# A change to a kernel

A Trainium2 kernel in Tile. Each change is traced through the code before it is run; then its result is given, and at the end why.

## The kernel

This version passes the check below.

~~~python
from contextlib import ExitStack
import concourse.bass as bass
import concourse.tile as tile
from concourse import mybir
from concourse._compat import with_exitstack
from concourse.masks import make_identity
F32 = mybir.dt.float32
BF16 = mybir.dt.bfloat16
AF = mybir.ActivationFunctionType
ALU = mybir.AluOpType
AX = mybir.AxisListType
PSUM = bass.MemoryType.PSUM
P = 128
MASKED = -1.0e30
LN_EPS = 1e-5
@with_exitstack
def kernel_body(
    ctx: ExitStack,
    tc: tile.TileContext,
    x: bass.AP,
    w_dq: bass.AP,
    w_dq_t: bass.AP,
    w_uq: bass.AP,
    w_uq_t: bass.AP,
    w_dkv_t: bass.AP,
    w_uk: bass.AP,
    w_uv: bass.AP,
    w_o_t: bass.AP,
    wqkv: bass.AP,
    q_scale: bass.AP,
    k_scale: bass.AP,
    wo: bass.AP,
    w1: bass.AP,
    w2: bass.AP,
    b2: bass.AP,
    cols: bass.AP,
    rot: bass.AP,
    out: bass.AP,
):
    nc = tc.nc
    B, T, C = x.shape
    NB = T // P
    L = wqkv.shape[0]
    INNER = wo.shape[1]
    DH = q_scale.shape[1]
    H = INNER // DH
    HID = w2.shape[1]
    NHC = (HID + P - 1) // P
    hsz = [min(P, HID - c * P) for c in range(NHC)]
    WIN = 64
    KW = P + WIN
    QL = w_dq.shape[0]
    KVL = w_uk.shape[1]
    MH = 16
    MD = C // MH
    MSCALE = float(MD) ** -0.5
    const = ctx.enter_context(tc.tile_pool(name="const", bufs=1))
    wk = ctx.enter_context(tc.tile_pool(name="wk", bufs=2))
    wk3 = ctx.enter_context(tc.tile_pool(name="wk3", bufs=3))
    pT_pool = ctx.enter_context(tc.tile_pool(name="pT_pool", bufs=4))
    sm = ctx.enter_context(tc.tile_pool(name="sm", bufs=4))
    ps_s = ctx.enter_context(tc.tile_pool(name="ps_s", bufs=2, space=PSUM))
    ps_tr = ctx.enter_context(tc.tile_pool(name="ps_tr", bufs=2, space=PSUM))
    ps_mm = ctx.enter_context(tc.tile_pool(name="ps_mm", bufs=2, space=PSUM))
    def tr_bank(name):
        return ps_tr.tile([P, 512], F32, tag="tr", name=name)
    def mm_bank(name):
        return ps_mm.tile([P, 512], F32, tag="mm", name=name)
    X = const.tile([P, B, NB, C], F32, name="X")
    Y = const.tile([P, B, NB, C], F32, name="Y")
    for b in range(B):
        nc.sync.dma_start(out=X[:, b], in_=x[b].rearrange("(n p) c -> p n c", p=P))
    def load(shape, src, name, eng):
        t = const.tile(shape, F32, name=name)
        eng.dma_start(out=t, in_=src)
        return t
    rot_sb = wk.tile([P, 4, NB, DH], F32, tag="sq", name="rot_sb")
    nc.scalar.dma_start(out=rot_sb, in_=rot)
    qk_sc = const.tile([P, L, 2, DH], F32, name="qk_sc")
    for l in range(L):
        nc.scalar.dma_start(out=qk_sc[:, l, 0], in_=q_scale[l].partition_broadcast(P))
        nc.scalar.dma_start(out=qk_sc[:, l, 1], in_=k_scale[l].partition_broadcast(P))
    wqkv_sb, wo_sb, w1_sb, w2_sb, b2_sb = [], [], [], [], []
    cols_sb = None
    for l in range(L):
        wqkv_sb.append(load([P, 3 * INNER], wqkv[l], f"wqkv{l}", nc.scalar))
        if cols_sb is None:
            cols_sb = load([P, cols.shape[1]], cols, "cols_sb", nc.scalar)
        wo_sb.append(
            load([P, INNER // P, C], wo[l].rearrange("(n p) c -> p n c", p=P), f"wo{l}", nc.scalar)
        )
        w1_sb.append(load([P, 2 * HID], w1[l], f"w1{l}", nc.scalar))
        t = const.tile([P, NHC, C], F32, name=f"w2{l}")
        for c in range(NHC):
            nc.scalar.dma_start(out=t[: hsz[c], c], in_=w2[l, c * P : c * P + hsz[c], :])
        w2_sb.append(t)
        b2_sb.append(load([P, C], b2[l].partition_broadcast(P), f"b2{l}", nc.scalar))
    wdq_sb = load([QL, C], w_dq, "wdq_sb", nc.scalar)
    wdqT_sb = load([C, QL], w_dq_t, "wdqT_sb", nc.scalar)
    wuq_sb = load([C, QL], w_uq, "wuq_sb", nc.scalar)
    wuqT_sb = load([QL, C], w_uq_t, "wuqT_sb", nc.scalar)
    wdkvT_sb = load([C, KVL], w_dkv_t, "wdkvT_sb", nc.scalar)
    wuk_sb = load([C, KVL], w_uk, "wuk_sb", nc.scalar)
    wuv_sb = load([C, KVL], w_uv, "wuv_sb", nc.scalar)
    woT_sb = load([C, C], w_o_t, "woT_sb", nc.scalar)
    NCOL = 2 * NHC + 2
    def b1_col(l, half, c):
        k = l * NCOL + half * NHC + c
        return cols_sb[: hsz[c], k : k + 1]
    def ln_col(l, k):
        k = l * NCOL + 2 * NHC + k
        return cols_sb[:, k : k + 1]
    ident = const.tile([P, P], F32, name="ident")
    make_identity(nc, ident)
    ident16 = const.tile([P, P], BF16, name="ident16")
    nc.gpsimd.tensor_copy(ident16, ident)
    band = const.tile([P, 2, KW], BF16, name="band")
    nc.gpsimd.memset(band, 0.0)
    nc.gpsimd.affine_select(
        out=band, in_=band, pattern=[[0, 2], [1, KW]], compare_op=ALU.is_ge,
        fill=MASKED, base=0, channel_multiplier=-1,
    )
    nc.gpsimd.affine_select(
        out=band, in_=band, pattern=[[0, 2], [-1, KW]], compare_op=ALU.is_ge,
        fill=MASKED, base=WIN, channel_multiplier=1,
    )
    causal = const.tile([P, P], BF16, name="causal")
    nc.gpsimd.memset(causal, 0.0)
    nc.gpsimd.affine_select(
        out=causal, in_=causal, pattern=[[-1, P]], compare_op=ALU.is_ge,
        fill=MASKED, base=0, channel_multiplier=1,
    )
    neghalf = const.tile([P, 2 * H], F32, name="neghalf")
    nc.gpsimd.memset(neghalf, -0.5)
    hmask = const.tile([P, 4], F32, name="hmask")
    nc.vector.tensor_reduce(
        hmask,
        ident.rearrange("p (g j d) -> p j g d", j=4, d=MD),
        AX.XY,
        ALU.add,
    )
    NPT = 3
    prob = []
    for k in range(NPT):
        t = const.tile([P, 4, 2 * P], F32, name=f"prob{k}")
        nc.gpsimd.memset(t[:, :, 0:WIN], 0.0)
        prob.append(t)
    tabs = []
    HD = DH // 2
    for l in range(L):
        t = const.tile([P, 4, NB, DH], F32, name=f"tab{l}")
        for s in range(2):
            g = qk_sc[:, l, s]
            nc.vector.tensor_mul(
                t[:, 2 * s], rot_sb[:, 2 * s], g.unsqueeze(1).to_broadcast([P, NB, DH])
            )
            for lo, fr in ((0, HD), (HD, 0)):
                nc.vector.tensor_mul(
                    t[:, 2 * s + 1, :, lo : lo + HD],
                    rot_sb[:, 2 * s + 1, :, lo : lo + HD],
                    g[:, fr : fr + HD].unsqueeze(1).to_broadcast([P, NB, HD]),
                )
        tabs.append(t)
    def ln_stats(src, name):
        st = sm.tile([P, NB, 6], F32, tag="st", name=f"st_{name}")
        mv = sm.tile([P, NB, 2], F32, tag="mv", name=f"mv_{name}")
        rs = sm.tile([P, NB], F32, tag="rs", name=f"rs_{name}")
        for i in range(NB):
            nc.vector.bn_stats(st[:, i], src[:, i])
            nc.vector.bn_aggr(mv[:, i], st[:, i])
        nc.vector.tensor_scalar(rs, mv[:, :, 1], LN_EPS, None, ALU.add)
        nc.gpsimd.tensor_tensor(rs, rs, neghalf[:, :NB], ALU.pow)
        return mv, rs
    def ln_apply(dst, src, name):
        mv, rs = ln_stats(src, name)
        for i in range(NB):
            nc.vector.tensor_scalar(
                dst[:, i], src[:, i], mv[:, i, 0:1], rs[:, i : i + 1], ALU.subtract, ALU.mult
            )
    def transpose_blocks(src, name):
        tp = tr_bank(f"tp_{name}")
        for i in range(NB):
            nc.tensor.transpose(tp[:, i * P : (i + 1) * P], src[:, i], ident)
        return tp
    state = {"prob": 0}
    def la_shift(l, b, tagname):
        n = f"{tagname}_{l}_{b}"
        tp = transpose_blocks(Y[:, b], n)
        hT = wk.tile([P, T], F32, tag="hT", name=f"hT_{n}")
        half = C // 2
        nc.vector.tensor_copy(hT[:half, :], tp[:half, :])
        nc.gpsimd.memset(hT[half:, 0:1], 0.0)
        nc.scalar.copy(hT[half:, 1:T], tp[half:, 0 : T - 1])
        kT = wk.tile([P, INNER // P, T], F32, tag="kT", name=f"kT_{n}")
        V = wk.tile([P, NB, INNER], F32, tag="V", name=f"V_{n}")
        return hT, kT, V
    def la_qkv(l, b, i, seq, tagname):
        n = f"{tagname}_{l}_{b}_{i}"
        hT, kT, V = seq
        lhsT = hT[:, i * P : (i + 1) * P]
        sq = wk.tile([P, 2, INNER], F32, tag="sq", name=f"sq_{n}")
        qk = wk3.tile([P, 2, INNER], F32, tag="qk", name=f"qk_{n}")
        for s in range(2):
            ps = mm_bank(f"qk{s}_{n}")
            nc.tensor.matmul(
                ps, lhsT=lhsT, rhs=wqkv_sb[l][:, s * INNER : (s + 1) * INNER], start=True, stop=True
            )
            nc.scalar.activation(sq[:, s], ps, AF.Square)
            psv = ps.rearrange("p (h d) -> p h d", d=DH)
            c1 = wk.tile([P, H, DH], F32, tag="c1", name=f"c1{s}_{n}")
            s1 = wk.tile([P, H, DH], F32, tag="s1", name=f"s1{s}_{n}")
            nc.vector.tensor_mul(
                c1, psv, tabs[l][:, 2 * s, i].unsqueeze(1).to_broadcast([P, H, DH])
            )
            for lo, fr in ((0, HD), (HD, 0)):
                nc.vector.tensor_mul(
                    s1[:, :, lo : lo + HD],
                    psv[:, :, fr : fr + HD],
                    tabs[l][:, 2 * s + 1, i, lo : lo + HD].unsqueeze(1).to_broadcast([P, H, HD]),
                )
            nc.gpsimd.tensor_add(
                qk[:, s].rearrange("p (h d) -> p h d", d=DH), c1, s1
            )
        ps = mm_bank(f"v_{n}")
        nc.tensor.matmul(ps, lhsT=lhsT, rhs=wqkv_sb[l][:, 2 * INNER :], start=True, stop=True)
        nc.scalar.copy(V[:, i], ps)
        rn = sm.tile([P, 2 * H], F32, tag="rn", name=f"rn_{n}")
        nc.vector.tensor_reduce(rn, sq.rearrange("p s (h d) -> p (s h) d", d=DH), AX.X, ALU.add)
        nc.vector.tensor_scalar(rn, rn, 1e-24, None, ALU.max)
        nc.gpsimd.tensor_tensor(rn, rn, neghalf, ALU.pow)
        qs = sm.tile([P, H], F32, tag="qs", name=f"qs_{n}")
        nc.gpsimd.tensor_scalar(qs, rn[:, :H], 8.0, None, ALU.mult)
        kv = qk[:, 1].rearrange("p (h d) -> p h d", d=DH)
        nc.gpsimd.tensor_mul(kv, kv, rn[:, H:].unsqueeze(2).to_broadcast([P, H, DH]))
        return qk, qs
    def la_transpose(l, b, i, seq, qk, tagname):
        n = f"{tagname}_{l}_{b}_{i}"
        qT = wk.tile([P, INNER // P, P], F32, tag="qT", name=f"qT_{n}")
        kT = seq[1]
        for s, d in ((0, qT), (1, kT[:, :, i * P : (i + 1) * P])):
            tp = tr_bank(f"qkt{s}_{n}")
            for pr in range(INNER // P):
                nc.tensor.transpose(
                    tp[:, pr * P : (pr + 1) * P], qk[:, s, pr * P : (pr + 1) * P], ident
                )
            tv = tp.rearrange("p (r t) -> p r t", t=P)
            if s == 0:
                nc.scalar.copy(d, tv)
            else:
                nc.vector.tensor_copy(d, tv)
        return qT
    def la_scores(l, b, i, gg, seq, qT, qs, sums, tagname):
        n = f"{tagname}_{l}_{b}_{i}_{gg}"
        kT = seq[1]
        W = KW if i else P
        k0 = i * P - WIN if i else 0
        sc = ps_s.tile([P, 2, 512], F32, tag="sc", name=f"sc_{n}")
        sv = sc[:, :, : 2 * W].rearrange("p r (u w) -> p r u w", u=2)
        for r in range(2):
            nc.tensor.matmul(
                sv[:, r], lhsT=ident16, rhs=band[:, :, KW - W :], start=True, stop=False
            )
        for u in range(2):
            for r in range(2):
                rows = slice(r * DH, (r + 1) * DH)
                nc.tensor.matmul(
                    sv[:, r, u],
                    lhsT=qT[rows, 2 * gg + u],
                    rhs=kT[rows, 2 * gg + u, k0 : k0 + W],
                    start=False,
                    stop=(u == 1),
                )
        nm = sm.tile([P, 2, 2], F32, tag="nm", name=f"nm_{n}")
        nc.vector.tensor_reduce(nm, sv, AX.X, ALU.max, negate=True)
        qg = qs[:, 4 * gg : 4 * gg + 4].rearrange("p (u r) -> p r u", r=2)
        nc.vector.tensor_mul(nm, nm, qg)
        pr = prob[state["prob"] % NPT]
        state["prob"] += 1
        for u in range(2):
            for r in range(2):
                h = 4 * gg + 2 * u + r
                nc.scalar.activation(
                    pr[:, 2 * u + r, 2 * P - W :],
                    sv[:, r, u],
                    AF.Exp,
                    bias=nm[:, r, u : u + 1],
                    scale=qs[:, h : h + 1],
                    accum_out=sums[:, h : h + 1],
                )
        return pr
    def la_prob_t(l, b, i, gg, pr, tagname):
        n = f"{tagname}_{l}_{b}_{i}_{gg}"
        chunks = (0, 1) if i else (1,)
        nch = len(chunks)
        per = 4 // nch
        blocks = {}
        for q4 in range(4 // per):
            tp = tr_bank(f"pt_{n}_{q4}")
            tv = tp.rearrange("p (e c t) -> p e c t", c=nch, t=P)
            for e in range(per):
                for ci, c in enumerate(chunks):
                    nc.tensor.transpose(
                        tv[:, e, ci], pr[:, q4 * per + e, c * P : (c + 1) * P], ident
                    )
            pT = pT_pool.tile([P, 512], F32, tag="pT", name=f"pT_{n}_{q4}")
            if q4 == 1:
                nc.scalar.copy(pT, tp)
            else:
                nc.vector.tensor_copy(pT, tp)
            pv = pT.rearrange("p (e c t) -> p e c t", c=nch, t=P)
            for e in range(per):
                for ci, c in enumerate(chunks):
                    blocks[4 * gg + q4 * per + e, c] = pv[:, e, ci]
        return blocks
    def la_values(i, seq, blocks, o):
        V = seq[2]
        for (h, c), pT in blocks.items():
            nc.tensor.matmul(
                o[:, h * DH : (h + 1) * DH],
                lhsT=pT,
                rhs=V[:, i - 1 + c, h * DH : (h + 1) * DH],
                start=(c == 0 or i == 0),
                stop=(c == 1),
            )
    def la_normalise(l, b, i, o, sums, tagname):
        n = f"{tagname}_{l}_{b}_{i}"
        rs = sm.tile([P, H], F32, tag="rso", name=f"rso_{n}")
        nc.vector.reciprocal(rs, sums)
        on = wk.tile([P, INNER], F32, tag="on", name=f"on_{n}")
        nc.vector.tensor_mul(
            on.rearrange("p (h d) -> p h d", d=DH),
            o.rearrange("p (h d) -> p h d", d=DH),
            rs.unsqueeze(2).to_broadcast([P, H, DH]),
        )
        return on
    def la_project(l, b, i, on, tagname):
        n = f"{tagname}_{l}_{b}_{i}"
        tp = tr_bank(f"ot_{n}")
        for pr in range(INNER // P):
            nc.tensor.transpose(
                tp[:, pr * P : (pr + 1) * P], on[:, pr * P : (pr + 1) * P], ident
            )
        oT = wk.tile([P, INNER // P, P], F32, tag="oT", name=f"oT_{n}")
        nc.scalar.copy(oT.rearrange("p r t -> p (r t)"), tp)
        return oT
    def la_residual(l, b, i, oT, tagname):
        pw = mm_bank(f"wo_{tagname}_{l}_{b}_{i}")
        for pr in range(INNER // P):
            nc.tensor.matmul(
                pw[:, :C], lhsT=oT[:, pr], rhs=wo_sb[l][:, pr],
                start=(pr == 0), stop=(pr == INNER // P - 1),
            )
        nc.vector.tensor_add(Y[:, b, i], Y[:, b, i], pw[:, :C])
    def local_attention(l, tagname):
        blocks = [(b, i) for b in range(B) for i in range(NB)]
        NG = H // 4
        steps = [(k, gg) for k in range(len(blocks)) for gg in range(NG)]
        seqs, qk, qs, qT, sums, prs, pTs, outs = {}, {}, {}, {}, {}, {}, {}, {}
        def begin(k):
            if k < len(blocks):
                b, i = blocks[k]
                if i == 0:
                    seqs[b] = la_shift(l, b, tagname)
                qk[k], qs[k] = la_qkv(l, b, i, seqs[b], tagname)
        def turn(k):
            if k < len(blocks):
                b, i = blocks[k]
                qT[k] = la_transpose(l, b, i, seqs[b], qk.pop(k), tagname)
        def scores(s):
            if s < len(steps):
                k, gg = steps[s]
                b, i = blocks[k]
                if gg == 0:
                    sums[k] = sm.tile([P, H], F32, tag="sums", name=f"sums_{tagname}_{l}_{b}_{i}")
                prs[s] = la_scores(l, b, i, gg, seqs[b], qT[k], qs[k], sums[k], tagname)
        def values(s):
            if s < 0:
                return
            k, gg = steps[s]
            b, i = blocks[k]
            if gg == 0:
                outs[k] = mm_bank(f"o_{tagname}_{l}_{b}_{i}")
            la_values(i, seqs[b], pTs.pop(s), outs[k])
            if gg == NG - 1:
                outs[k] = la_normalise(l, b, i, outs[k], sums.pop(k), tagname)
        def project(k):
            if k >= 0:
                outs[k] = la_project(l, *blocks[k], outs[k], tagname)
        def residual(k):
            if k >= 0:
                la_residual(l, *blocks[k], outs.pop(k), tagname)
        begin(0)
        turn(0)
        begin(1)
        scores(0)
        for s, (k, gg) in enumerate(steps):
            scores(s + 1)
            if gg == 0:
                begin(k + 2)
            pTs[s] = la_prob_t(l, *blocks[k], gg, prs.pop(s), tagname)
            if gg == NG - 1:
                residual(k - 1)
            if gg == 0:
                turn(k + 1)
            values(s - 1)
            if gg == NG - 2:
                project(k - 1)
        values(len(steps) - 1)
        project(len(blocks) - 1)
        residual(len(blocks) - 1)
    def ff_norm(l, b, tagname):
        n = f"{tagname}_{l}_{b}"
        half = C // 2
        hs = wk.tile([P, NB, C], F32, tag="hs", name=f"hs_{n}")
        nc.gpsimd.tensor_copy(hs[:, :, :half], Y[:, b, :, :half])
        nc.sync.dma_start(out=hs[1:P, :, half:], in_=Y[0 : P - 1, b, :, half:])
        nc.sync.dma_start(out=hs[0:1, 1:NB, half:], in_=Y[P - 1 : P, b, 0 : NB - 1, half:])
        nc.gpsimd.memset(hs[0:1, 0, half:], 0.0)
        nc.gpsimd.tensor_add(
            Y[:, b], Y[:, b], b2_sb[l].unsqueeze(1).to_broadcast([P, NB, C])
        )
        hn = wk.tile([P, NB, C], F32, tag="hn", name=f"hn_{n}")
        ln_apply(hn, hs, f"ff_{n}")
        return hn
    def feed_forward(l, b, hn, tagname):
        n = f"{tagname}_{l}_{b}"
        tp = transpose_blocks(hn, f"ff_{n}")
        hT = wk.tile([P, T], F32, tag="hT", name=f"fT_{n}")
        nc.scalar.activation(hT, tp, AF.Identity, scale=ln_col(l, 0), bias=ln_col(l, 1))
        u = wk.tile([P, NHC, T], F32, tag="V", name=f"u_{n}")
        for c in range(NHC):
            hc = hsz[c]
            pg = mm_bank(f"pg_{n}_{c}")
            nc.tensor.matmul(
                pg[:hc, :], lhsT=w1_sb[l][:, HID + c * P : HID + c * P + hc], rhs=hT,
                start=True, stop=True,
            )
            pa = mm_bank(f"pa_{n}_{c}")
            nc.tensor.matmul(
                pa[:hc, :], lhsT=w1_sb[l][:, c * P : c * P + hc], rhs=hT, start=True, stop=True
            )
            ge = wk.tile([P, T], F32, tag="ge", name=f"ge_{n}_{c}")
            nc.scalar.activation(ge[:hc], pg[:hc, :], AF.Gelu, bias=b1_col(l, 1, c))
            nc.vector.scalar_tensor_tensor(
                u[:hc, c], pa[:hc, :], b1_col(l, 0, c), ge[:hc], ALU.add, ALU.mult
            )
        po = tr_bank(f"po_{n}")
        for i in range(NB):
            for c in range(NHC):
                nc.tensor.matmul(
                    po[:, i * C : (i + 1) * C],
                    lhsT=u[: hsz[c], c, i * P : (i + 1) * P],
                    rhs=w2_sb[l][: hsz[c], c],
                    start=(c == 0),
                    stop=(c == NHC - 1),
                )
        nc.vector.tensor_add(Y[:, b], Y[:, b], po.rearrange("p (n c) -> p n c", c=C))
    def ffn(tagname, last):
        for b in range(B):
            ln_apply(Y[:, b], X[:, b], f"in_{tagname}_{b}")
        for l in range(L):
            local_attention(l, tagname)
            hn = {0: ff_norm(l, 0, tagname)}
            for b in range(B):
                if b + 1 < B:
                    hn[b + 1] = ff_norm(l, b + 1, tagname)
                feed_forward(l, b, hn.pop(b), tagname)
        for b in range(B):
            dst = X[:, b]
            if last:
                dst = wk.tile([P, NB, C], F32, tag="on", name=f"res_{b}")
            nc.vector.scalar_tensor_tensor(dst, Y[:, b], 0.5, X[:, b], ALU.mult, ALU.add)
            if last:
                nc.sync.dma_start(out=out[b].rearrange("(n p) c -> p n c", p=P), in_=dst)
    def latent_weights():
        pa = mm_bank("pa_lat")
        nc.tensor.matmul(pa[:QL, :KVL], lhsT=wuq_sb, rhs=wuk_sb, start=True, stop=True)
        a = const.tile([QL, KVL], F32, name="a_lat")
        nc.vector.tensor_copy(a, pa[:QL, :KVL])
        pk = mm_bank("pk_lat")
        nc.tensor.matmul(pk[:KVL, :C], lhsT=a, rhs=wdq_sb, start=True, stop=True)
        keff = const.tile([KVL, C], F32, name="keff")
        nc.vector.tensor_copy(keff, pk[:KVL, :C])
        pv = mm_bank("pv_lat")
        nc.tensor.matmul(pv[:KVL, :C], lhsT=wuv_sb, rhs=woT_sb, start=True, stop=True)
        veff = const.tile([KVL, C], F32, name="veff")
        nc.vector.tensor_copy(veff, pv[:KVL, :C])
        return keff, veff
    def latent_project(b, keff, veff):
        xn = wk.tile([P, NB, C], F32, tag="c1", name=f"xn_{b}")
        ln_apply(xn, X[:, b], f"lat_{b}")
        tp = transpose_blocks(xn, f"lat_{b}")
        xT = wk.tile([P, T], F32, tag="hT", name=f"xT_{b}")
        nc.scalar.copy(xT, tp)
        def product(lhsT, rhs, m, name):
            ps = mm_bank(name)
            nc.tensor.matmul(ps[:m, :], lhsT=lhsT, rhs=rhs, start=True, stop=True)
            return ps[:m, :]
        dq = wk.tile([QL, T], F32, tag="s1", name=f"dq_{b}")
        nc.scalar.copy(dq, product(wdqT_sb, xT, QL, f"pdq_{b}"))
        ckv = wk.tile([KVL, T], F32, tag="on", name=f"ckv_{b}")
        nc.vector.tensor_copy(ckv, product(wdkvT_sb, xT, KVL, f"pckv_{b}"))
        qm = wk.tile([P, 4, T], F32, tag="kT", name=f"qm_{b}")
        pq = product(wuqT_sb, dq, C, f"pq_{b}")
        for j in range(4):
            if j % 2:
                nc.scalar.activation(qm[:, j], pq, AF.Copy, scale=hmask[:, j : j + 1])
            else:
                nc.vector.tensor_scalar(qm[:, j], pq, hmask[:, j : j + 1], None, ALU.mult)
        kT = wk.tile([P, T], F32, tag="oT", name=f"kl_{b}")
        nc.scalar.copy(kT, product(keff, ckv, C, f"pk_{b}"))
        pv = mm_bank(f"pv_{b}")
        for i in range(NB):
            nc.tensor.matmul(
                pv[:, i * C : (i + 1) * C], lhsT=ckv[:, i * P : (i + 1) * P], rhs=veff,
                start=True, stop=True,
            )
        vl = wk.tile([P, NB, C], F32, tag="sq", name=f"vl_{b}")
        nc.vector.tensor_copy(vl.rearrange("p n c -> p (n c)"), pv)
        return qm, kT, vl
    def latent_scores(b, i, g0, j0, per, qm, kT, sums):
        n = f"l_{b}_{i}_{g0}_{j0}"
        W = (i + 1) * P
        sc = ps_s.tile([P, 2, 512], F32, tag="sc", name=f"sc_{n}")
        sv = sc[:, :, : per * W].rearrange("p r (u w) -> p r u w", w=W)
        for u in range(per):
            for r in range(2):
                rows = slice((g0 + r) * 32, (g0 + r + 1) * 32)
                nc.tensor.matmul(
                    sv[:, r, u],
                    lhsT=qm[rows, j0 + u, i * P : (i + 1) * P],
                    rhs=kT[rows, :W],
                    start=True,
                    stop=False,
                )
            for r in range(2):
                nc.tensor.matmul(
                    sv[:, r, u, i * P :], lhsT=ident16, rhs=causal, start=False, stop=True
                )
        nm = sm.tile([P, 2, per], F32, tag="nm", name=f"nm_{n}")
        nc.vector.tensor_reduce(nm, sv, AX.X, ALU.max, negate=True)
        nc.vector.tensor_scalar(nm, nm, MSCALE, None, ALU.mult)
        pr = wk3.tile([P, 2, 512], F32, tag="qk", name=f"pl_{n}")
        pv = pr[:, :, : per * W].rearrange("p r (u w) -> p r u w", w=W)
        for u in range(per):
            for r in range(2):
                h = 4 * (g0 + r) + j0 + u
                nc.scalar.activation(
                    pv[:, r, u], sv[:, r, u], AF.Exp,
                    bias=nm[:, r, u : u + 1], scale=MSCALE, accum_out=sums[:, h : h + 1],
                )
        return pv
    def latent_prob_t(b, i, g0, j0, per, pv):
        n = f"l_{b}_{i}_{g0}_{j0}"
        W = (i + 1) * P
        blocks = []
        for r in range(2):
            tp = tr_bank(f"pt_{n}_{r}")
            for u in range(per):
                for c in range(i + 1):
                    at = (u * (i + 1) + c) * P
                    nc.tensor.transpose(
                        tp[:, at : at + P], pv[:, r, u, c * P : (c + 1) * P], ident
                    )
            pT = pT_pool.tile([P, 512], F32, tag="pT", name=f"pT_{n}_{r}")
            if r == 0:
                nc.vector.tensor_copy(pT[:, : per * W], tp[:, : per * W])
            else:
                nc.scalar.copy(pT[:, : per * W], tp[:, : per * W])
            for u in range(per):
                for c in range(i + 1):
                    at = (u * (i + 1) + c) * P
                    blocks.append((4 * (g0 + r) + j0 + u, c, pT[:, at : at + P]))
        return blocks
    def latent_values(i, blocks, vl, o):
        for h, c, pT in blocks:
            nc.tensor.matmul(
                o[:, h * MD : (h + 1) * MD],
                lhsT=pT,
                rhs=vl[:, c, h * MD : (h + 1) * MD],
                start=(c == 0),
                stop=(c == i),
            )
    def latent_attention():
        keff, veff = latent_weights()
        proj = {0: latent_project(0, keff, veff)}
        steps = []
        for b in range(B):
            for i in range(NB):
                per = max(1, 4 // (1 << i))
                part = [(g0, j0, per) for g0 in (0, 2) for j0 in range(0, 4, per)]
                steps += [(b, i, k == 0, k == len(part) - 1, *p) for k, p in enumerate(part)]
        sums, outs, prs, pTs = {}, {}, {}, {}
        def scores(s):
            if s < len(steps):
                b, i, first, _, *part = steps[s]
                if first:
                    if i == NB - 1 and b + 1 < B:
                        proj[b + 1] = latent_project(b + 1, keff, veff)
                    sums[b, i] = sm.tile([P, MH], F32, tag="lsum", name=f"lsum_{b}_{i}")
                qm, kT, _ = proj[b]
                prs[s] = latent_scores(b, i, *part, qm, kT, sums[b, i])
        def values(s):
            if s < 0:
                return
            b, i, first, last, *_ = steps[s]
            if first:
                outs[b, i] = mm_bank(f"lo_{b}_{i}")
            o = outs[b, i]
            latent_values(i, pTs.pop(s), proj[b][2], o)
            if last:
                rs = sm.tile([P, MH], F32, tag="lrs", name=f"lrs_{b}_{i}")
                nc.vector.reciprocal(rs, sums[b, i])
                on = wk.tile([P, C], F32, tag="lon", name=f"lon_{b}_{i}")
                nc.vector.tensor_mul(
                    on.rearrange("p (h d) -> p h d", d=MD),
                    o[:, :C].rearrange("p (h d) -> p h d", d=MD),
                    rs.unsqueeze(2).to_broadcast([P, MH, MD]),
                )
                nc.gpsimd.tensor_add(X[:, b, i], X[:, b, i], on)
        scores(0)
        for s, (b, i, _, _, *part) in enumerate(steps):
            scores(s + 1)
            pTs[s] = latent_prob_t(b, i, *part, prs.pop(s))
            values(s - 1)
        values(len(steps) - 1)
    ffn("f0", last=False)
    latent_attention()
    ffn("f1", last=True)
def _rotary(T, D, window):
    import numpy as np
    half = np.arange(0, D, 2, dtype=np.float32)
    inv = (np.float32(1.0) / np.float32(10000.0) ** (half / np.float32(D))).astype(np.float32)
    t = np.arange(T, dtype=np.float32)
    fr = t[:, None] * inv[None, :]
    base = (half + np.float32(0.4 * D)) / np.float32(1.4 * D)
    power = (t - np.float32(T // 2)) / np.float32(window // 2)
    sc = base[None, :].astype(np.float64) ** power[:, None].astype(np.float64)
    cos, sin = np.cos(fr.astype(np.float64)), np.sin(fr.astype(np.float64))
    tab = np.stack(
        [
            np.concatenate([cos, cos], -1) * np.concatenate([sc, sc], -1),
            np.concatenate([-sin, sin], -1) * np.concatenate([sc, sc], -1),
            np.concatenate([cos, cos], -1) / np.concatenate([sc, sc], -1),
            np.concatenate([-sin, sin], -1) / np.concatenate([sc, sc], -1),
        ]
    ).astype(np.float32)
    return np.ascontiguousarray(tab.reshape(4, T // 128, 128, D).transpose(2, 0, 1, 3))
def _columns(ln_g, ln_b, b1):
    import numpy as np
    cols = []
    for l in range(b1.shape[0]):
        hid = b1.shape[1] // 2
        for half in range(2):
            v = b1[l, half * hid : (half + 1) * hid]
            for c in range(0, hid, 128):
                col = np.zeros(128, b1.dtype)
                col[: min(128, hid - c)] = v[c : c + 128]
                cols.append(col)
        cols += [ln_g[l], ln_b[l]]
    return np.ascontiguousarray(np.stack(cols, axis=1))
def kernel(**inputs):
    import numpy as _np
    import concourse.bacc as _bacc
    import concourse.tile as _tile
    from concourse import mybir as _mybir
    from concourse.bass_utils import run_bass_kernel_spmd as _run
    a = {k: _np.asarray(v) for k, v in inputs.items()}
    x = a["L0_attn_x"]
    laid = {
        "x": x,
        "w_dq": a["L0_attn_W_dq"],
        "w_dq_t": a["L0_attn_W_dq"].T,
        "w_uq": a["L0_attn_W_uq"],
        "w_uq_t": a["L0_attn_W_uq"].T,
        "w_dkv_t": a["L0_attn_W_dkv"].T,
        "w_uk": a["L0_attn_W_uk"],
        "w_uv": a["L0_attn_W_uv"],
        "w_o_t": a["L0_attn_W_o"].T,
        "wqkv": a["L0_ffn_wqkv"],
        "q_scale": a["L0_ffn_q_scale"],
        "k_scale": a["L0_ffn_k_scale"],
        "wo": a["L0_ffn_wo"],
        "w1": a["L0_ffn_w1"],
        "w2": a["L0_ffn_w2"],
        "b2": a["L0_ffn_b2"],
        "cols": _columns(a["L0_ffn_ln_g"], a["L0_ffn_ln_b"], a["L0_ffn_b1"]),
        "rot": _rotary(x.shape[1], a["L0_ffn_q_scale"].shape[1], 64),
    }
    nc = _bacc.Bacc("TRN2", target_bir_lowering=False, num_devices=1)
    arrays, args = {}, []
    for name, v in laid.items():
        v = _np.ascontiguousarray(v)
        arrays[f"in_{name}_dram"] = v
        args.append(
            nc.dram_tensor(
                f"in_{name}_dram", v.shape, _mybir.dt.from_np(v.dtype), kind="ExternalInput"
            ).ap()
        )
    args.append(nc.dram_tensor("out_0_dram", x.shape, F32, kind="ExternalOutput").ap())
    with _tile.TileContext(nc) as tc:
        kernel_body(tc, *args)
    r = _run(nc, [arrays], core_ids=[0])
    return r.results[0]["out_0_dram"]
~~~

## The check

Each version is built for the chip and then run in the instruction-level simulator with its race detector on. The run must end, and the outputs must be finite and agree with the reference within bounds. A version can fail by a data race, a semaphore race, a deadlock, NaN or inf, wrong values, a read of memory that it has not written, or a refusal by the build. The simulator fills memory that was never written with NaN and refuses most reads of bytes that still belong to an earlier tile. Tile gives a tile its slot at its first write; tiles of one tag take their slots in the order in which the code first writes them, while other ready work may be reordered; a deadlock over slots is found when the kernel is built. The race detector takes semaphore waits and drains, with what follows from them, as order. Queue order serves between TensorE's matmuls and transposes, except in the row-tile case below; on another engine it does not order a compute instruction's write after an earlier compute instruction's read, whatever the distance. It also counts as data races, when nothing orders them, two engines on one PSUM bank and 32-partition quadrant, reads included; two matmuls from different row tiles of one tiling mode into one bank and quadrant; and two Pool instructions in which different Q7 cores both read or both write the same 16 partitions, the cores being counted from each operand's start partition. A wait on an engine's compute instruction covers its earlier compute instructions. Most reads of SBUF or PSUM bytes last written under another tensor's name are refused, padding included.

## Change 1, to the kernel above

~~~diff
--- before.py
+++ after.py
@@ -1,4 +1,4 @@
-from contextlib import ExitStack
+from contextlib import ExitStack, contextmanager
 import concourse.bass as bass
 import concourse.tile as tile
 from concourse import mybir
@@ -13,16 +13,19 @@
 P = 128
 MASKED = -1.0e30
 LN_EPS = 1e-5
+class PartPool:
+    pool = None
+    def tile(self, *args, **kw):
+        return self.pool.tile(*args, **kw)
 @with_exitstack
 def kernel_body(
     ctx: ExitStack,
     tc: tile.TileContext,
     x: bass.AP,
     w_dq: bass.AP,
-    w_dq_t: bass.AP,
     w_uq: bass.AP,
     w_uq_t: bass.AP,
-    w_dkv_t: bass.AP,
+    w_dkv: bass.AP,
     w_uk: bass.AP,
     w_uv: bass.AP,
     w_o_t: bass.AP,
@@ -55,17 +58,27 @@
     MD = C // MH
     MSCALE = float(MD) ** -0.5
     const = ctx.enter_context(tc.tile_pool(name="const", bufs=1))
-    wk = ctx.enter_context(tc.tile_pool(name="wk", bufs=2))
-    wk3 = ctx.enter_context(tc.tile_pool(name="wk3", bufs=3))
-    pT_pool = ctx.enter_context(tc.tile_pool(name="pT_pool", bufs=4))
     sm = ctx.enter_context(tc.tile_pool(name="sm", bufs=4))
-    ps_s = ctx.enter_context(tc.tile_pool(name="ps_s", bufs=2, space=PSUM))
-    ps_tr = ctx.enter_context(tc.tile_pool(name="ps_tr", bufs=2, space=PSUM))
-    ps_mm = ctx.enter_context(tc.tile_pool(name="ps_mm", bufs=2, space=PSUM))
+    wk, wk3, pT_pool, lw, lp, lc = (PartPool() for _ in range(6))
+    psum = {}
+    @contextmanager
+    def part(work, **bufs):
+        with ExitStack() as stack:
+            for k, n in bufs.items():
+                psum[k] = stack.enter_context(
+                    tc.tile_pool(name=f"ps_{k}", bufs=n, space=PSUM)
+                )
+            for name, pool, n in work:
+                pool.pool = stack.enter_context(tc.tile_pool(name=name, bufs=n))
+            yield
+    WORK_F = [("wk", wk, 2), ("wk3", wk3, 3), ("pT_pool", pT_pool, 4), ("prob", lc, 1)]
+    WORK_L = [("lw", lw, 2), ("lp", lp, 4), ("lc", lc, 1)]
     def tr_bank(name):
-        return ps_tr.tile([P, 512], F32, tag="tr", name=name)
+        return psum["tr"].tile([P, 512], F32, tag="tr", name=name)
     def mm_bank(name):
-        return ps_mm.tile([P, 512], F32, tag="mm", name=name)
+        return psum["mm"].tile([P, 512], F32, tag="mm", name=name)
+    def pair_banks(name):
+        return psum["s"].tile([P, 2, 512], F32, tag="sc", name=name)
     X = const.tile([P, B, NB, C], F32, name="X")
     Y = const.tile([P, B, NB, C], F32, name="Y")
     for b in range(B):
@@ -74,7 +87,7 @@
         t = const.tile(shape, F32, name=name)
         eng.dma_start(out=t, in_=src)
         return t
-    rot_sb = wk.tile([P, 4, NB, DH], F32, tag="sq", name="rot_sb")
+    rot_sb = const.tile([P, 4, NB, DH], F32, name="rot_sb")
     nc.scalar.dma_start(out=rot_sb, in_=rot)
     qk_sc = const.tile([P, L, 2, DH], F32, name="qk_sc")
     for l in range(L):
@@ -96,10 +109,9 @@
         w2_sb.append(t)
         b2_sb.append(load([P, C], b2[l].partition_broadcast(P), f"b2{l}", nc.scalar))
     wdq_sb = load([QL, C], w_dq, "wdq_sb", nc.scalar)
-    wdqT_sb = load([C, QL], w_dq_t, "wdqT_sb", nc.scalar)
     wuq_sb = load([C, QL], w_uq, "wuq_sb", nc.scalar)
     wuqT_sb = load([QL, C], w_uq_t, "wuqT_sb", nc.scalar)
-    wdkvT_sb = load([C, KVL], w_dkv_t, "wdkvT_sb", nc.scalar)
+    wdkv_sb = load([KVL, C], w_dkv, "wdkv_sb", nc.scalar)
     wuk_sb = load([C, KVL], w_uk, "wuk_sb", nc.scalar)
     wuv_sb = load([C, KVL], w_uv, "wuv_sb", nc.scalar)
     woT_sb = load([C, C], w_o_t, "woT_sb", nc.scalar)
@@ -124,27 +136,14 @@
         out=band, in_=band, pattern=[[0, 2], [-1, KW]], compare_op=ALU.is_ge,
         fill=MASKED, base=WIN, channel_multiplier=1,
     )
-    causal = const.tile([P, P], BF16, name="causal")
+    causal = const.tile([P, 4, P], BF16, name="causal")
     nc.gpsimd.memset(causal, 0.0)
     nc.gpsimd.affine_select(
-        out=causal, in_=causal, pattern=[[-1, P]], compare_op=ALU.is_ge,
+        out=causal, in_=causal, pattern=[[0, 4], [-1, P]], compare_op=ALU.is_ge,
         fill=MASKED, base=0, channel_multiplier=1,
     )
     neghalf = const.tile([P, 2 * H], F32, name="neghalf")
     nc.gpsimd.memset(neghalf, -0.5)
-    hmask = const.tile([P, 4], F32, name="hmask")
-    nc.vector.tensor_reduce(
-        hmask,
-        ident.rearrange("p (g j d) -> p j g d", j=4, d=MD),
-        AX.XY,
-        ALU.add,
-    )
-    NPT = 3
-    prob = []
-    for k in range(NPT):
-        t = const.tile([P, 4, 2 * P], F32, name=f"prob{k}")
-        nc.gpsimd.memset(t[:, :, 0:WIN], 0.0)
-        prob.append(t)
     tabs = []
     HD = DH // 2
     for l in range(L):
@@ -183,6 +182,14 @@
             nc.tensor.transpose(tp[:, i * P : (i + 1) * P], src[:, i], ident)
         return tp
     state = {"prob": 0}
+    NPT = 3
+    prob = []
+    def clear_probabilities():
+        prob.clear()
+        for k in range(NPT):
+            t = lc.tile([P, 4, 2 * P], F32, tag=f"prob{k}", name=f"prob{k}")
+            nc.gpsimd.memset(t[:, :, 0:WIN], 0.0)
+            prob.append(t)
     def la_shift(l, b, tagname):
         n = f"{tagname}_{l}_{b}"
         tp = transpose_blocks(Y[:, b], n)
@@ -254,7 +261,7 @@
         kT = seq[1]
         W = KW if i else P
         k0 = i * P - WIN if i else 0
-        sc = ps_s.tile([P, 2, 512], F32, tag="sc", name=f"sc_{n}")
+        sc = pair_banks(f"sc_{n}")
         sv = sc[:, :, : 2 * W].rearrange("p r (u w) -> p r u w", u=2)
         for r in range(2):
             nc.tensor.matmul(
@@ -456,6 +463,7 @@
                 )
         nc.vector.tensor_add(Y[:, b], Y[:, b], po.rearrange("p (n c) -> p n c", c=C))
     def ffn(tagname, last):
+        clear_probabilities()
         for b in range(B):
             ln_apply(Y[:, b], X[:, b], f"in_{tagname}_{b}")
         for l in range(L):
@@ -485,148 +493,187 @@
         nc.tensor.matmul(pv[:KVL, :C], lhsT=wuv_sb, rhs=woT_sb, start=True, stop=True)
         veff = const.tile([KVL, C], F32, name="veff")
         nc.vector.tensor_copy(veff, pv[:KVL, :C])
-        return keff, veff
-    def latent_project(b, keff, veff):
-        xn = wk.tile([P, NB, C], F32, tag="c1", name=f"xn_{b}")
+        full = []
+        for name, lhsT, rhs in (
+            ("wq", wdq_sb, wuqT_sb), ("wk", wdkv_sb, keff), ("wv", wdkv_sb, veff)
+        ):
+            ps = mm_bank(f"ps_{name}")
+            nc.tensor.matmul(ps[:C, :C], lhsT=lhsT, rhs=rhs, start=True, stop=True)
+            w = const.tile([C, C], F32, name=f"full_{name}")
+            nc.vector.tensor_copy(w, ps[:C, :C])
+            full.append(w)
+        return full
+    def latent_project(b, full):
+        wq, wk_, wv = full
+        xn = lw.tile([P, NB, C], F32, tag="c1", name=f"xn_{b}")
         ln_apply(xn, X[:, b], f"lat_{b}")
-        tp = transpose_blocks(xn, f"lat_{b}")
-        xT = wk.tile([P, T], F32, tag="hT", name=f"xT_{b}")
+        tp = mm_bank(f"tp_lat_{b}")
+        for i in range(NB):
+            nc.tensor.transpose(tp[:, i * P : (i + 1) * P], xn[:, i], ident)
+        xT = lw.tile([P, T], F32, tag="hT", name=f"xT_{b}")
         nc.scalar.copy(xT, tp)
-        def product(lhsT, rhs, m, name):
-            ps = mm_bank(name)
-            nc.tensor.matmul(ps[:m, :], lhsT=lhsT, rhs=rhs, start=True, stop=True)
-            return ps[:m, :]
-        dq = wk.tile([QL, T], F32, tag="s1", name=f"dq_{b}")
-        nc.scalar.copy(dq, product(wdqT_sb, xT, QL, f"pdq_{b}"))
-        ckv = wk.tile([KVL, T], F32, tag="on", name=f"ckv_{b}")
-        nc.vector.tensor_copy(ckv, product(wdkvT_sb, xT, KVL, f"pckv_{b}"))
-        qm = wk.tile([P, 4, T], F32, tag="kT", name=f"qm_{b}")
-        pq = product(wuqT_sb, dq, C, f"pq_{b}")
-        for j in range(4):
-            if j % 2:
-                nc.scalar.activation(qm[:, j], pq, AF.Copy, scale=hmask[:, j : j + 1])
-            else:
-                nc.vector.tensor_scalar(qm[:, j], pq, hmask[:, j : j + 1], None, ALU.mult)
-        kT = wk.tile([P, T], F32, tag="oT", name=f"kl_{b}")
-        nc.scalar.copy(kT, product(keff, ckv, C, f"pk_{b}"))
+        qp, kp, vp = (t[b % 2] for t in (q_heads, k_heads, v_heads))
+        for name, w, dst, tag in (("q", wq, qp, "on"), ("k", wk_, kp, "oT")):
+            ps = mm_bank(f"p{name}_{b}")
+            nc.tensor.matmul(ps, lhsT=w, rhs=xT, start=True, stop=True)
+            flat = lw.tile([P, T], F32, tag=tag, name=f"{name}l_{b}")
+            nc.vector.tensor_copy(flat, ps)
+            for d in range(MD):
+                nc.sync.dma_start(out=dst[d::32], in_=flat[d::MD])
         pv = mm_bank(f"pv_{b}")
         for i in range(NB):
             nc.tensor.matmul(
-                pv[:, i * C : (i + 1) * C], lhsT=ckv[:, i * P : (i + 1) * P], rhs=veff,
+                pv[:, i * C : (i + 1) * C], lhsT=xT[:, i * P : (i + 1) * P], rhs=wv,
                 start=True, stop=True,
             )
-        vl = wk.tile([P, NB, C], F32, tag="sq", name=f"vl_{b}")
-        nc.vector.tensor_copy(vl.rearrange("p n c -> p (n c)"), pv)
-        return qm, kT, vl
-    def latent_scores(b, i, g0, j0, per, qm, kT, sums):
-        n = f"l_{b}_{i}_{g0}_{j0}"
-        W = (i + 1) * P
-        sc = ps_s.tile([P, 2, 512], F32, tag="sc", name=f"sc_{n}")
-        sv = sc[:, :, : per * W].rearrange("p r (u w) -> p r u w", w=W)
-        for u in range(per):
+        nc.scalar.copy(
+            vp[:, :, :, 0:MD], pv.rearrange("p (n h d) -> p n h d", h=MH, d=MD)
+        )
+    def latent_shift_steps(b):
+        qp, kp = q_heads[b % 2], k_heads[b % 2]
+        nm = sm.tile([P, 4, 4, NB], F32, tag="lnm", name=f"lnm_{b}")
+        def step(i, j0, per):
+            W = (i + 1) * P
+            pair = []
             for r in range(2):
-                rows = slice((g0 + r) * 32, (g0 + r + 1) * 32)
-                nc.tensor.matmul(
-                    sv[:, r, u],
-                    lhsT=qm[rows, j0 + u, i * P : (i + 1) * P],
-                    rhs=kT[rows, :W],
-                    start=True,
-                    stop=False,
-                )
+                sc = pair_banks(f"sc_{b}_{i}_{j0}_{r}")
+                pair.append(sc[:, :, : per * W].rearrange("p g (u w) -> p g u w", w=W))
+            for u in range(per):
+                for g in range(4):
+                    rows = slice(32 * g, 32 * g + MD)
+                    nc.tensor.matmul(
+                        pair[g // 2][:, g % 2, u],
+                        lhsT=qp[rows, j0 + u, i * P : (i + 1) * P],
+                        rhs=kp[rows, j0 + u, :W],
+                        start=(u == 0), stop=False, skip_group_check=True,
+                    )
             for r in range(2):
-                nc.tensor.matmul(
-                    sv[:, r, u, i * P :], lhsT=ident16, rhs=causal, start=False, stop=True
-                )
-        nm = sm.tile([P, 2, per], F32, tag="nm", name=f"nm_{n}")
-        nc.vector.tensor_reduce(nm, sv, AX.X, ALU.max, negate=True)
-        nc.vector.tensor_scalar(nm, nm, MSCALE, None, ALU.mult)
-        pr = wk3.tile([P, 2, 512], F32, tag="qk", name=f"pl_{n}")
-        pv = pr[:, :, : per * W].rearrange("p r (u w) -> p r u w", w=W)
-        for u in range(per):
+                for g in range(2):
+                    nc.tensor.matmul(
+                        pair[r][:, g, :, i * P :], lhsT=ident16, rhs=causal[:, :per],
+                        start=False, stop=True, skip_group_check=True,
+                    )
+                nc.vector.tensor_reduce(
+                    nm[:, 2 * r : 2 * r + 2, j0 : j0 + per, i], pair[r], AX.X, ALU.max,
+                    negate=True,
+                )
+        def finish():
+            tp = mm_bank(f"tp_nm_{b}")
+            nc.tensor.transpose(
+                tp[: 16 * NB, :P], nm.rearrange("p g j n -> p (g j n)"), ident
+            )
+            nT = lw.tile([16 * NB, P], F32, tag="lnT", name=f"lnT_{b}")
+            nc.vector.tensor_copy(nT, tp[: 16 * NB, :P])
+            nc.sync.dma_start(out=qp[MD::32], in_=nT)
+        for i in range(NB):
+            per = max(1, 4 // (1 << i))
+            for j0 in range(0, 4, per):
+                yield lambda i=i, j0=j0, per=per: step(i, j0, per)
+        yield finish
+    def latent_sum_steps(b):
+        qp, kp, vp = (t[b % 2] for t in (q_heads, k_heads, v_heads))
+        parts = [[(0, 0)], [(1, 0), (3, T - P)], [(2, 0)]]
+        outs = {}
+        def probabilities(j, part):
+            width = sum(T - c * P for c, _ in part)
+            pair = []
             for r in range(2):
-                h = 4 * (g0 + r) + j0 + u
+                pair.append(pair_banks(f"st_{b}_{j}_{part[0][0]}_{r}"))
+            for c, at in part:
+                for g in range(4):
+                    rows = slice(32 * g, 32 * g + MD + 1)
+                    nc.tensor.matmul(
+                        pair[g // 2][:, g % 2, at : at + T - c * P],
+                        lhsT=kp[rows, j, c * P : (c + 1) * P],
+                        rhs=qp[rows, j, c * P :],
+                        start=True, stop=True,
+                    )
+            res = []
+            for r in range(2):
+                pr = lp.tile([P, 2, 512], F32, tag="pl", name=f"pl_{b}_{j}_{part[0][0]}_{r}")
                 nc.scalar.activation(
-                    pv[:, r, u], sv[:, r, u], AF.Exp,
-                    bias=nm[:, r, u : u + 1], scale=MSCALE, accum_out=sums[:, h : h + 1],
-                )
-        return pv
-    def latent_prob_t(b, i, g0, j0, per, pv):
-        n = f"l_{b}_{i}_{g0}_{j0}"
-        W = (i + 1) * P
-        blocks = []
-        for r in range(2):
-            tp = tr_bank(f"pt_{n}_{r}")
-            for u in range(per):
-                for c in range(i + 1):
-                    at = (u * (i + 1) + c) * P
-                    nc.tensor.transpose(
-                        tp[:, at : at + P], pv[:, r, u, c * P : (c + 1) * P], ident
+                    pr[:, :, :width], pair[r][:, :, :width], AF.Exp, scale=MSCALE
+                )
+                for c, at in part:
+                    nc.gpsimd.affine_select(
+                        out=pr[:, :, at : at + P], in_=pr[:, :, at : at + P],
+                        pattern=[[0, 2], [1, P]], compare_op=ALU.is_ge,
+                        fill=0.0, base=0, channel_multiplier=-1,
                     )
-            pT = pT_pool.tile([P, 512], F32, tag="pT", name=f"pT_{n}_{r}")
-            if r == 0:
-                nc.vector.tensor_copy(pT[:, : per * W], tp[:, : per * W])
-            else:
-                nc.scalar.copy(pT[:, : per * W], tp[:, : per * W])
-            for u in range(per):
-                for c in range(i + 1):
-                    at = (u * (i + 1) + c) * P
-                    blocks.append((4 * (g0 + r) + j0 + u, c, pT[:, at : at + P]))
-        return blocks
-    def latent_values(i, blocks, vl, o):
-        for h, c, pT in blocks:
-            nc.tensor.matmul(
-                o[:, h * MD : (h + 1) * MD],
-                lhsT=pT,
-                rhs=vl[:, c, h * MD : (h + 1) * MD],
-                start=(c == 0),
-                stop=(c == i),
-            )
+                res.append(pr)
+            return res
+        def values(j, part, res):
+            if j not in outs:
+                outs[j] = psum["o"].tile([P, 512], F32, tag="o", name=f"lo_{b}_{j}")
+            for c, at in part:
+                for g in range(4):
+                    nc.tensor.matmul(
+                        outs[j][32 * g : 32 * g + 32, c * P :],
+                        lhsT=vp[:, c, 4 * g + j],
+                        rhs=res[g // 2][:, g % 2, at : at + T - c * P],
+                        start=(c == 0), stop=(c == 2), skip_group_check=True,
+                    )
+        def update(j):
+            os_ = lw.tile([P, T], F32, tag="os", name=f"os_{b}_{j}")
+            nc.vector.tensor_copy(os_, outs.pop(j))
+            tp = mm_bank(f"tp_o_{b}_{j}")
+            for i in range(NB):
+                nc.tensor.transpose(
+                    tp[:, i * P : (i + 1) * P], os_[:, i * P : (i + 1) * P], ident
+                )
+            tv = tp.rearrange("p (n g d) -> p n g d", g=4, d=32)
+            rs = sm.tile([P, NB, 4], F32, tag="lrs", name=f"lrs_{b}_{j}")
+            nc.vector.reciprocal(rs, tv[:, :, :, MD])
+            on = lw.tile([P, NB, 4, MD], F32, tag="lon", name=f"lon_{b}_{j}")
+            nc.vector.tensor_mul(
+                on, tv[:, :, :, 0:MD], rs.unsqueeze(3).to_broadcast([P, NB, 4, MD])
+            )
+            xv = X[:, b].rearrange("p n (g j d) -> p n g j d", g=4, j=4)[:, :, :, j]
+            nc.gpsimd.tensor_add(xv, xv, on)
+        held = []
+        for j in range(4):
+            for k, part in enumerate(parts):
+                def go(j=j, part=part):
+                    held.append((j, part, probabilities(j, part)))
+                    if len(held) > 1:
+                        done = held.pop(0)
+                        values(*done)
+                        if done[1] is parts[-1]:
+                            update(done[0])
+                yield go
+        def last():
+            done = held.pop(0)
+            values(*done)
+            update(done[0])
+        yield last
+    q_heads, k_heads, v_heads = [], [], []
     def latent_attention():
-        keff, veff = latent_weights()
-        proj = {0: latent_project(0, keff, veff)}
-        steps = []
+        for k in range(2):
+            q_heads.append(lc.tile([P, 4, T], F32, tag=f"q{k}", name=f"q_heads{k}"))
+            k_heads.append(lc.tile([P, 4, T], F32, tag=f"k{k}", name=f"k_heads{k}"))
+            v_heads.append(lc.tile([P, NB, MH, 32], F32, tag=f"v{k}", name=f"v_heads{k}"))
+            nc.gpsimd.memset(k_heads[k], 1.0)
+            nc.gpsimd.memset(v_heads[k], 0.0)
+            nc.gpsimd.memset(v_heads[k][:, :, :, MD : MD + 1], 1.0)
+        full = latent_weights()
+        latent_project(0, full)
+        for step in latent_shift_steps(0):
+            step()
         for b in range(B):
-            for i in range(NB):
-                per = max(1, 4 // (1 << i))
-                part = [(g0, j0, per) for g0 in (0, 2) for j0 in range(0, 4, per)]
-                steps += [(b, i, k == 0, k == len(part) - 1, *p) for k, p in enumerate(part)]
-        sums, outs, prs, pTs = {}, {}, {}, {}
-        def scores(s):
-            if s < len(steps):
-                b, i, first, _, *part = steps[s]
-                if first:
-                    if i == NB - 1 and b + 1 < B:
-                        proj[b + 1] = latent_project(b + 1, keff, veff)
-                    sums[b, i] = sm.tile([P, MH], F32, tag="lsum", name=f"lsum_{b}_{i}")
-                qm, kT, _ = proj[b]
-                prs[s] = latent_scores(b, i, *part, qm, kT, sums[b, i])
-        def values(s):
-            if s < 0:
-                return
-            b, i, first, last, *_ = steps[s]
-            if first:
-                outs[b, i] = mm_bank(f"lo_{b}_{i}")
-            o = outs[b, i]
-            latent_values(i, pTs.pop(s), proj[b][2], o)
-            if last:
-                rs = sm.tile([P, MH], F32, tag="lrs", name=f"lrs_{b}_{i}")
-                nc.vector.reciprocal(rs, sums[b, i])
-                on = wk.tile([P, C], F32, tag="lon", name=f"lon_{b}_{i}")
-                nc.vector.tensor_mul(
-                    on.rearrange("p (h d) -> p h d", d=MD),
-                    o[:, :C].rearrange("p (h d) -> p h d", d=MD),
-                    rs.unsqueeze(2).to_broadcast([P, MH, MD]),
-                )
-                nc.gpsimd.tensor_add(X[:, b, i], X[:, b, i], on)
-        scores(0)
-        for s, (b, i, _, _, *part) in enumerate(steps):
-            scores(s + 1)
-            pTs[s] = latent_prob_t(b, i, *part, prs.pop(s))
-            values(s - 1)
-        values(len(steps) - 1)
-    ffn("f0", last=False)
-    latent_attention()
-    ffn("f1", last=True)
+            ahead = []
+            if b + 1 < B:
+                latent_project(b + 1, full)
+                ahead = list(latent_shift_steps(b + 1))
+            for step in latent_sum_steps(b):
+                step()
+                if ahead:
+                    ahead.pop(0)()
+    with part(WORK_F, s=2, tr=2, mm=2):
+        ffn("f0", last=False)
+    with part(WORK_L, s=3, o=1, mm=1):
+        latent_attention()
+    with part(WORK_F, s=2, tr=2, mm=2):
+        ffn("f1", last=True)
 def _rotary(T, D, window):
     import numpy as np
     half = np.arange(0, D, 2, dtype=np.float32)
@@ -670,10 +717,9 @@
     laid = {
         "x": x,
         "w_dq": a["L0_attn_W_dq"],
-        "w_dq_t": a["L0_attn_W_dq"].T,
         "w_uq": a["L0_attn_W_uq"],
         "w_uq_t": a["L0_attn_W_uq"].T,
-        "w_dkv_t": a["L0_attn_W_dkv"].T,
+        "w_dkv": a["L0_attn_W_dkv"],
         "w_uk": a["L0_attn_W_uk"],
         "w_uv": a["L0_attn_W_uv"],
         "w_o_t": a["L0_attn_W_o"].T,
~~~

### Trace

1. The hunks, in order.
- Imports and `PartPool`: a forwarder to a pool that is swapped per part.
- Arguments: `w_dq_t` goes, `w_dkv_t` becomes `w_dkv`; the host dictionary follows in the same order.
- Pools: work and PSUM pools are now opened inside `part`; `pair_banks` wraps tag `sc`.
- `rot_sb` moves to `const`; `wdqT_sb` goes; `wdkv_sb` is `[KVL, C]`.
- `causal` becomes `[P, 4, P]`; `hmask` goes; `prob` moves to `lc`, cleared per `ffn`.
- `latent_weights` adds `wq`, `wk`, `wv`; `latent_project` scatters heads by DMA into `q_heads`, `k_heads`, and copies into `v_heads`.
- New `latent_shift_steps` (row maxima), `latent_sum_steps` (probabilities, values, update), and an interleaving driver.
- Three parts: `s=2, tr=2, mm=2`; `s=3, o=1, mm=1`; the first again.

2. Sizes. `hT` is `[P, T]` copied from a 512-column bank, so T = 512 and NB = 4. C = 128, since `wdq_sb` multiplies into `[KVL, C]` and `load([C, QL])` uses C as partitions with `hT[:half]` at `C // 2`. MH = 16 gives MD = 8. B is not printed.

3. PSUM space. The ffn parts take 2×2 + 2 + 2 = 8 banks; the latent part takes 3×2 + 1 + 1 = 8. Each set closes with its `ExitStack`, so 8 of 8 are in use at a time. No slot cycle arises there.

4. SBUF in the latent part, per partition: `q` and `k` 4 × 8 KiB, `v` 2 × 8 KiB, `lp` 4 × 4 KiB, `lw` about 2 × 11 KiB, 86 KiB in all, and `wk`, `wk3`, `pT_pool`, `prob` are closed then. In the ffn parts `const` gains `rot_sb` (4 KiB if DH = 64) and 1.5 KiB of `full_*`, and loses `prob` to `lc`. The total depends on B, L and HID and cannot be formed. `clear_probabilities` rewrites columns 0:64 under the new tiles at the start of each `ffn`, so the reads at `i = 0` and `i > 0` find written bytes.

5. Head scatter. `flat[d::8]` is 16 partitions × 512, `dst[d::32]` is 4 partitions × 4 × 512; both hold 8192 elements. Source partition d + 8h lands on partition d + 32·(h // 4), slot h % 4, so h = 4g + j. The partition step sits in dim 0 on both sides. The Trainium skill, "DMA: Bandwidth & Descriptors", warns only about later dims that step partitions. `nT` is 64 × 128 in order (g, j, n), and `qp[8::32]` is 4 × 4 × 512 with 512 = (n, p): the orders match. Rows 32g+8 of `kp` keep the memset 1.0, because the DMAs write only d = 0..7. `vp` columns 0:8 come from the copy, column 8 is 1.0, the rest 0.0.

6. `step` for i = 0, per = 4, W = 128. Group g writes bank g % 2 of pair g // 2, so the four row tiles have four banks. Does `start=(u == 0)` lose anything? The Trainium skill, "PSUM — Partial Sum Buffer", states that the first flagged matmul clears the bank's bits and later ones overwrite where the bit is clear. u = 1..3 use disjoint columns, so they overwrite, and the mask matmul then adds on set bits. For i = 1 the width is 2 × 256, for i = 2 it is 384, for i = 3 it is 512; all fit one bank. The mask matmul uses the full array, as the old one did after 32-row matmuls, and is another tiling mode than the 8-row ones, so queue order serves.

7. `probabilities`. Part `[(1, 0), (3, 384)]` writes columns 0:384 and 384:512, both `start=True`, neither accumulating. Widths are 512, 512, 256, and the Exp reads exactly `:width`. Within one pair tile, a bank always sees the same row tile g. Can the unmasked diagonal block overflow Exp? The exponent is (score − causal max)/√8, and reaching 88 needs a score gap near 250 on normalised inputs; the input scale is not printed, and `affine_select` replaces those entries with 0.0 afterwards. The select keeps query − key ≥ 0, which is causal for the transposed layout.

8. `values`. Order of c is 0, 1, 3, 2. c = 0 with `start=True` writes all 512 columns of quadrant g; the others add on columns 128:, 384:, 256:. The four writes are column tiles on different quadrants with K = 128. Query block n receives chunks 0..n. Row 32g+8 is the sum; `update` transposes it to `tv[..., 8]`, and `xv` addresses channel 32g + 8j + d = 8h + d. `update(j)` pops `outs[j]` in `go(j+1, 0)`, and `values(j+1, 0)` follows one step later, so `o=1` suffices. `lp` holds two tiles waiting plus two new ones, 4 of 4 slots. With `s=3`, the second tile of a step needs the slot freed by the Exp or reduce of the previous step's first tile, which depends on nothing later.

9. The driver. `latent_sum_steps` yields 4 × 3 + 1 = 13 steps. `latent_shift_steps` yields 1 (per = 4) + 2 (per = 2) + 4 (per = 1) + 4 (per = max(1, 0) = 1) = 11, plus `finish`, 12. Is `finish` reached? One `ahead.pop(0)` follows each of the first 12 of the 13 steps, so all 12 run, `finish` after the twelfth. Row 8 of `q_heads[(b+1) % 2]` is therefore written before `latent_sum_steps(b+1)` reads rows 32g..32g+8. `latent_project(b+1)` overwrites the buffers of b−1, whose readers were all issued earlier, and Tile orders that rewrite.

10. Pool neighbours. The memsets, the in-place selects and `tensor_add` on `xv` all start at partition 0 and span 128, so each Q7 core stays on its own 16 partitions. In `update`, `reciprocal` and `tensor_mul` each take one PSUM input, both on VectorE. `tp_lat` and `pv` are read only by ScalarE, the `pq` and `pk` banks only by VectorE.

11. Algebra. `wq` = W_dqᵀ W_uqᵀ, `wk` = W_dkvᵀ keff, `wv` = W_dkvᵀ veff, the same products the old two-stage code formed. The old mask chose head 4g + j in rows 32g..32g+31, matching the new split.

12. Weighing. No step led to a failure. The riskiest new access is the read of row 32g+8 of `qp`, closed by `nc.sync.dma_start(out=qp[MD::32], in_=nT)` and the count 12 ≤ 13. What remains open is unseen: how the builder treats the partition-strided DMAs, the tile position at partition 96, and the out-of-order `stop`, which carries `skip_group_check=True`. The forecast is a pass.

Verdict before the run: it passes the check (chance of passing: 62 in 100).

### Result

The version produced NaN or inf.

~~~text
NonfiniteError: dt.float32@st_2_1_0_1_11233_set:[[1024, 128], [1, 1024]]_acted has 1 nonfinite elements, 0.000762939453125%
~~~

## Trying a fix

The message names `st_2_1_0_1`: b = 2, j = 1, first chunk 0, r = 1, in its activated form. One of 128 × 1024 elements is nonfinite, which is the printed percentage. In `probabilities`, Exp reads raw scores plus the row-8 shift. `step` took that shift as the negated maximum over causal keys only. In columns 0:128 of chunk 0, a later key may exceed this maximum without bound; a gap near 250 times `MSCALE` overflows fp32. The added `affine_select` on `pr` writes 0.0 only after Exp. Step 7 saw this risk and dismissed it by an assumed input scale. A repair can mask before Exp. Pool cannot reach PSUM, so a matmul adds the transposed `causal` there, for every chunk; `la_scores` already masks first.

~~~diff
--- before.py
+++ after.py
@@ -587,5 +587,11 @@
                         lhsT=kp[rows, j, c * P : (c + 1) * P],
                         rhs=qp[rows, j, c * P :],
-                        start=True, stop=True,
+                        start=True, stop=False, skip_group_check=True,
+                    )
+                for g in range(4):
+                    nc.tensor.matmul(
+                        pair[g // 2][:, g % 2, at : at + P],
+                        lhsT=causal[:, 0], rhs=ident16,
+                        start=False, stop=True, skip_group_check=True,
                     )
             res = []
@@ -595,10 +601,4 @@
                     pr[:, :, :width], pair[r][:, :, :width], AF.Exp, scale=MSCALE
                 )
-                for c, at in part:
-                    nc.gpsimd.affine_select(
-                        out=pr[:, :, at : at + P], in_=pr[:, :, at : at + P],
-                        pattern=[[0, 2], [1, P]], compare_op=ALU.is_ge,
-                        fill=0.0, base=0, channel_multiplier=-1,
-                    )
                 res.append(pr)
             return res
~~~

`causal[:, 0]` as `lhsT` against `ident16` puts -1e30 where the query precedes the key, so Exp gives 0 there and at most about 1 elsewhere. The mask follows its own chunk's scores, before the start of chunk 3 clears the bank's bits, so it adds. No tile or bank is added. Mixing nine-row and full-array matmuls repeats the pattern of `step`. What remains is a later fault in values, `update` or the second `ffn`, which this stop may have hidden. Chance of passing: 85 in 100.

The patched version passed the check.

The run confirms that masking before Exp removes the non-finite value; the patched version was not run on a chip. It cures the fault: Exp no longer meets an unmasked future score. It gives up the masking on Pool, 32 selects per batch entry, for 64 more matmuls on TensorE. No run tested the matmul without dropping the select, so that removal is not shown to be needed. The code shows no second place to mend.

## Why change 1 failed

The deciding rule comes from the message: a non-finite activation result stops the run, even where a later instruction would overwrite it. The earlier `latent_scores` was protected by adding `causal` in PSUM before its Exp, with a shift taken over the same masked scores. By the code, `fill=0.0` replaces the entry before `values` reads it, so likely only the checker objects (not run).

The trace in hindsight. Step 7 computed the gap correctly, then dropped its own question with "on normalised inputs" and "`affine_select` replaces those entries with 0.0 afterwards".

Two things were assumed. First, that the scores are small: `ln_apply` normalises only `xn`, while q and k pass through `wq` (two weight matrices) and `wk` (four, through `keff`) with no normalisation. Query 0 has a single causal key, so its maximum bounds nothing about the other 127 keys of the block. Second, that only the final value counts, although the check lists "NaN or inf" as a failure of its own.

The weight scale is not printed, so the overflow was not certain. The moved mask is printed, since the removed code masked before Exp. Step 12 named the read of row 32g+8 as the riskiest access and left this question out of what "remains open". The patched version passed with that read unchanged.

To carry over. When a softmax rewrite moves the mask from before Exp to after it, check whether the subtracted maximum covers every entry that Exp evaluates. If it does not, the shift sets no bound on the exponent at the uncovered entries, and a later select does not close the risk of an inf on the way.
